# A change to a kernel

A Trainium2 kernel in Tile for eight cores. Each change is traced through the code before it is run; then its result is given, and at the end why.

## The inputs

From the reference program:

~~~python
kernel_name = 'mk_decoder_preln_d1_seqx_r4_9e4102'
~~~

The reference program's inputs, by name, type and shape, before any split over the cores:

~~~text
x: bfloat16 [4, 512, 512]
ctx_2048: bfloat16 [4, 512, 512]
L0_attn_W_qkv: bfloat16 [8192, 512]
L0_attn_W_z: bfloat16 [4096, 512]
L0_attn_W_b: bfloat16 [32, 512]
L0_attn_W_a: bfloat16 [32, 512]
L0_attn_conv_w: bfloat16 [8192, 1, 4]
L0_attn_dt_bias: bfloat16 [32]
L0_attn_A_log: bfloat16 [32]
L0_attn_norm_w: bfloat16 [128]
L0_attn_W_out: bfloat16 [512, 4096]
L0_ffn_w1: bfloat16 [2048, 512]
L0_ffn_w2: bfloat16 [512, 2048]
~~~

## The kernel

This version passes the check below.

~~~python
import concourse.bass as bass
from concourse import mybir
F32 = mybir.dt.float32
BF = mybir.dt.bfloat16
F16 = mybir.dt.float16
I32 = mybir.dt.int32
ET = mybir.EngineType
AF = mybir.ActivationFunctionType
ALU = mybir.AluOpType
AX = mybir.AxisListType
PSUM = bass.MemoryType.PSUM
DRAM = bass.MemoryType.DRAM
GRP = [list(range(8))]
def input_shard_spec():
    bt = ("core_a", "core_b")
    al = ("core_a", "core_b", "hbm")
    return {
        "x": (bt, None, None),
        "ctx_2048": (bt, None, None),
        "L0_attn_W_z": ("hbm", None),
        "L0_attn_W_b": ("hbm", None),
        "L0_attn_W_a": ("hbm", None),
        "L0_attn_dt_bias": ("hbm",),
        "L0_attn_A_log": ("hbm",),
        "L0_attn_W_out": (None, "hbm"),
        "L0_ffn_w1": (al, None),
        "L0_ffn_w2": (al, None),
    }
DBG = None
def dump(nc, name, ap):
    if DBG is not None and name in DBG:
        nc.sync.dma_start(out=DBG[name][:], in_=ap)
def bc(ap, axis, n):
    u = ap.unsqueeze(axis)
    sh = list(u.shape)
    sh[axis] = n
    return u.broadcast_to(sh)
def kernel(tc, ins, outs):
    nc = tc.nc
    x, ctx = ins["x"], ins["ctx_2048"]
    Wqkv, Wz = ins["L0_attn_W_qkv"], ins["L0_attn_W_z"]
    cw = ins["L0_attn_conv_w"]
    Wo = ins["L0_attn_W_out"]
    out = outs[0]
    V, A, P, G, S = nc.vector, nc.scalar, nc.tensor, nc.gpsimd, nc.sync
    from contextlib import ExitStack
    with ExitStack() as st:
        cst = st.enter_context(tc.tile_pool(name="cst", bufs=1))
        fx = st.enter_context(tc.tile_pool(name="fx", bufs=1))
        ov = st.enter_context(tc.tile_pool(name="ov", bufs=1))
        ps_pool = st.enter_context(tc.tile_pool(name="ps", bufs=8, space=PSUM))
        dr = st.enter_context(tc.tile_pool(name="dr", bufs=1, space=DRAM))
        def ps(shape, dt=F32):
            return ps_pool.tile(shape, dt, tag="ps", name="ps")
        sp = S.partition_id()
        shalf = sp % 2
        spart = S.snap((sp // 2) * 2 + (1 - shalf))
        vp = V.partition_id()
        vhalf = vp % 2
        voff = [V.snap(vhalf * 64), V.snap(64 - vhalf * 64)]
        vpart = V.snap((vp // 2) * 2 + (1 - vhalf))
        xt = ov.tile([128, 4, 512], BF, name="xt", offset=0)
        for i in range(4):
            S.dma_start(out=xt[:, i, :], in_=x[0, i * 128:(i + 1) * 128, :])
        wabT = ov.tile([128, 4, 32], BF, name="wabT", offset=7168)
        S.dma_start_transpose(out=wabT[:, :, 0:16], in_=ins["L0_attn_W_a"][:, :])
        S.dma_start_transpose(out=wabT[:, :, 16:32], in_=ins["L0_attn_W_b"][:, :])
        def wpiece(src):
            t = ov.tile([128, 4, 512], BF, name="wst", tag="wst", bufs=4, offset=7680)
            S.dma_start_transpose(out=t[:], in_=src)
            return t
        wsrc = [Wqkv[bass.ds(shalf * 1024 + 2048 + i * 512, 512), :] for i in range(2)]
        wsrc += [Wqkv[bass.ds(shalf * 1024 + i * 512, 512), :] for i in range(2)]
        wsrc += [Wqkv[bass.ds(shalf * 2048 + 4096 + i * 512, 512), :] for i in range(4)]
        wsrc += [Wz[i * 512:(i + 1) * 512, :] for i in range(4)]
        pieces = {}
        def need(i):
            if i < 12 and i not in pieces:
                pieces[i] = wpiece(wsrc[i])
        vecs = cst.tile([1, 32], BF, name="vecs")
        S.dma_start(out=vecs[:, 0:16], in_=ins["L0_attn_dt_bias"][:].unsqueeze(0))
        S.dma_start(out=vecs[:, 16:32], in_=ins["L0_attn_A_log"][:].unsqueeze(0))
        cwn = ov.tile([32, 512], BF, name="cwn", offset=6144)
        cwf = cw[:, :, :].rearrange("(r c) o k -> r (c o k)", c=128)
        S.dma_start(out=cwn[0:8, :], in_=cwf[bass.ds(shalf * 8, 8), :])
        S.dma_start(out=cwn[8:16, :], in_=cwf[bass.ds(shalf * 8 + 16, 8), :])
        S.dma_start(out=cwn[16:32, :], in_=cwf[bass.ds(shalf * 16 + 32, 16), :])
        need(0)
        nwc = cst.tile([128, 1], BF, name="nwc")
        S.dma_start(out=nwc[:], in_=ins["L0_attn_norm_w"][:].unsqueeze(1))
        need(1)
        w1, w2 = ins["L0_ffn_w1"], ins["L0_ffn_w2"]
        w1n = ov.tile([128, 2, 512], BF, name="w1n", offset=83712)
        S.dma_start(out=w1n[:], in_=w1[:, :].rearrange("(a p) f -> p a f", p=128))
        w2n = ov.tile([64, 2048], BF, name="w2n", offset=85760)
        S.dma_start(out=w2n[:], in_=w2[:, :])
        need(2)
        need(3)
        WoT = fx.tile([128, 16, 512], BF, name="WoT")
        S.dma_start_transpose(out=WoT[:], in_=Wo[:, :])
        ident = cst.tile([128, 128], BF, name="ident")
        G.memset(ident[:], 0.0)
        G.affine_select(out=ident[:], in_=ident[:], compare_op=ALU.not_equal, fill=1.0, base=0,
                        pattern=[[-1, 128]], channel_multiplier=1)
        nhalf = cst.tile([128, 4], F32, name="nhalf")
        G.memset(nhalf[:], -0.5)
        istk = cst.tile([128, 64], BF, name="istk")
        G.memset(istk[:], 0.0)
        for j in range(2):
            G.affine_select(out=istk[:], in_=istk[:], compare_op=ALU.not_equal, fill=1.0, base=-64 * j,
                            pattern=[[-1, 64]], channel_multiplier=1)
        istk2 = cst.tile([128, 64], BF, name="istk2")
        G.tensor_scalar(istk2[:], istk[:], 2.0, None, op0=ALU.mult)
        u128 = cst.tile([128, 128], F32, name="u128")
        G.memset(u128[:], 1.0)
        G.affine_select(out=u128[:], in_=u128[:], compare_op=ALU.is_ge, fill=0.0, base=0,
                        pattern=[[1, 128]], channel_multiplier=-1)
        onesf = cst.tile([128, 128], F32, name="onesf")
        G.memset(onesf[:], 1.0)
        strict = cst.tile([128, 128], BF, name="strict")
        G.memset(strict[:], 1.0)
        G.affine_select(out=strict[:], in_=strict[:], compare_op=ALU.is_gt, fill=0.0, base=0,
                        pattern=[[1, 128]], channel_multiplier=-1)
        low = cst.tile([128, 128], BF, name="low")
        G.memset(low[:], 0.0)
        G.affine_select(out=low[:], in_=low[:], compare_op=ALU.is_ge, fill=-30000.0, base=0,
                        pattern=[[1, 128]], channel_multiplier=-1)
        sel = cst.tile([80, 16], BF, name="sel")
        G.memset(sel[:], 0.0)
        for m in range(3):
            G.affine_select(out=sel[:], in_=sel[:], compare_op=ALU.not_equal, fill=1.0, base=-32 * m,
                            pattern=[[-1, 16]], channel_multiplier=1)
        ones = cst.tile([128, 128], BF, name="ones")
        G.memset(ones[:], 1.0)
        small = st.enter_context(tc.tile_pool(name="small", bufs=4))
        def ln_stats(src_list, n):
            mv = small.tile([128, 4, 2], F32, name="mv")
            for i, s_ in enumerate(src_list):
                bs = small.tile([128, V.BN_STATS_DIM], F32, name="bs")
                V.bn_stats(bs[:], s_)
                V.bn_aggr(mv[:, i, :], bs[:])
            ve = small.tile([128, 4], F32, name="ve")
            V.tensor_scalar(ve[:, 0:n], mv[:, 0:n, 1], 1e-5, None, op0=ALU.add)
            rs = small.tile([128, 4], F32, name="rs")
            G.tensor_tensor(rs[:, 0:n], ve[:, 0:n], nhalf[:, 0:n], op=ALU.pow)
            return mv, rs
        def rsqrt_steps(dst, src, np_, n, pool, its):
            xh = pool.tile([128, n], F32, name="rqx", bufs=1)
            t = pool.tile([128, n], F32, name="rqt", bufs=1)
            V.tensor_scalar(dst.bitcast(I32), src.bitcast(I32), -0.5, 1597463007.0, op0=ALU.mult, op1=ALU.add)
            V.tensor_scalar(xh[0:np_, :], src, -0.5, None, op0=ALU.mult)
            for _ in range(its):
                V.tensor_tensor(t[0:np_, :], dst, dst, op=ALU.mult)
                V.tensor_tensor(t[0:np_, :], t[0:np_, :], xh[0:np_, :], op=ALU.mult)
                yield
                V.scalar_tensor_tensor(dst, t[0:np_, :], 1.5, dst, op0=ALU.add, op1=ALU.mult)
            yield
        hT = ov.tile([128, 4, 512], BF, name="hT", offset=24064)
        mv, rs = ln_stats([xt[:, i, :] for i in range(4)], 4)
        for i in range(4):
            xn = ov.tile([128, 512], BF, name="xn", tag="xn", bufs=2, offset=4096)
            V.tensor_scalar(xn[:], xt[:, i, :], mv[:, i, 0:1], rs[:, i:i + 1], op0=ALU.subtract, op1=ALU.mult)
            pt = ps([128, 4, 128], BF)
            for k in range(4):
                P.transpose(pt[:, k, :], xn[:, k * 128:(k + 1) * 128], ident[:])
            A.activation(hT[:, :, i * 128:(i + 1) * 128], pt[:], AF.Copy)
        pcw = ps([128, 4, 32], BF)
        for k in range(4):
            P.transpose(pcw[:, k, :], cwn[:, k::4], ident[0:32, 0:32])
        wcol = cst.tile([128, 4, 32], BF, name="wcol")
        V.tensor_copy(wcol[:], pcw[:])
        g = cst.tile([128, 64], F32, name="g")
        lnb = cst.tile([128, 64], F32, name="lnb")
        Gc = cst.tile([128, 2, 64], F32, name="Gc")
        ghl = cst.tile([80, 512], BF, name="ghl")
        G.memset(ghl[:], 0.0)
        eg = cst.tile([128, 64], F32, name="eg")
        egc = cst.tile([128, 64], F32, name="egc")
        gsl = cst.tile([128, 64], F32, name="gsl")
        ksl = cst.tile([128, 64], F32, name="ksl")
        kse = cst.tile([128, 64], F32, name="kse")
        Db = fx.tile([128, 4, 16, 128], BF, name="Db")
        dtm = ov.tile([128, 2, 4, 4, 128], F32, name="dtm", offset=98304)
        def gates():
            pab = ps([128, 4, 32])
            for tt in range(4):
                for k in range(4):
                    P.matmul(pab[:, tt, :], lhsT=hT[:, k, tt * 128:(tt + 1) * 128], rhs=wabT[:, k, :],
                             start=(k == 0), stop=(k == 3))
            pvec = ps([128, 32])
            P.matmul(pvec[:], lhsT=ones[0:1, :], rhs=vecs[:], start=True, stop=True)
            vbc = cst.tile([128, 32], F32, name="vbc")
            V.tensor_copy(vbc[:, 0:16], pvec[:, 0:16])
            A.activation(vbc[:, 16:32], pvec[:, 16:32], AF.Exp)
            gx = ov.tile([128, 4, 32], F32, name="gx", offset=93952)
            V.tensor_tensor(gx[:, :, 0:16], pab[:, :, 0:16], bc(vbc[:, 0:16], 1, 4), op=ALU.add)
            V.tensor_scalar(gx[:, :, 16:32], pab[:, :, 16:32], -1.0, None, op0=ALU.mult)
            ga = ov.tile([128, 4, 32], F32, name="ga", offset=94464)
            V.scalar_tensor_tensor(ga[:], gx[:], -1.0, gx[:], op0=ALU.mult, op1=ALU.max)
            A.activation(ga[:], ga[:], AF.Exp, scale=-1.0)
            A.activation(ga[:], ga[:], AF.Ln, bias=1.0)
            yield
            spl = ov.tile([128, 4, 32], F32, name="spl", offset=94976)
            V.scalar_tensor_tensor(spl[:], gx[:], 0.0, ga[:], op0=ALU.max, op1=ALU.add)
            V.scalar_tensor_tensor(g[:].rearrange("p (a h) -> p a h", a=4), spl[:, :, 0:16], -1.0,
                                   bc(vbc[:, 16:32], 1, 4), op0=ALU.mult, op1=ALU.mult)
            V.tensor_scalar(lnb[:].rearrange("p (a h) -> p a h", a=4), spl[:, :, 16:32], -1.0, None, op0=ALU.mult)
            yield
            yield
            pGT = ps([16, 512])
            for tt in range(4):
                P.matmul(pGT[:, tt * 128:(tt + 1) * 128], lhsT=g[:, tt * 16:(tt + 1) * 16], rhs=u128[:],
                         start=True, stop=True)
            pG = ps([128, 2, 64])
            for i, m in enumerate([u128[:], onesf[:]]):
                P.matmul(pG[:, i, :], lhsT=m, rhs=g[:], start=True, stop=True)
            gt32 = ov.tile([16, 512], F32, name="gt32", offset=78592)
            V.tensor_copy(gt32[:], pGT[:])
            V.tensor_copy(ghl[0:16, :], gt32[:])
            gr1 = ov.tile([16, 512], F32, name="gr1", offset=80640)
            V.tensor_tensor(gr1[:], gt32[:], ghl[0:16, :], op=ALU.subtract)
            gm16 = ov.tile([16, 512], BF, name="gm16", offset=82688)
            V.tensor_copy(gm16[:], gr1[:])
            V.tensor_copy(ghl[32:48, :], gm16[:])
            V.tensor_tensor(ghl[64:80, :], gr1[:], gm16[:], op=ALU.subtract)
            V.tensor_copy(Gc[:], pG[:])
            yield
            yield
            V.tensor_tensor(gsl[:], Gc[:, 0, :], lnb[:], op=ALU.subtract)
            V.tensor_tensor(ksl[:], Gc[:, 1, :], gsl[:], op=ALU.subtract)
        def decay(tt):
            for q in range(4):
                pd = ps([128, 4, 128])
                P.matmul(pd[:], lhsT=ident[:], rhs=bc(low[:], 1, 4), start=True, stop=False)
                for hi in range(4):
                    h = q * 4 + hi
                    P.matmul(pd[:, hi, :], lhsT=sel[:, h:h + 1].broadcast_to([80, 128]),
                             rhs=ghl[:, tt * 128:tt * 128 + 128], start=False, stop=(hi == 3))
                c0 = tt * 16 + q * 4
                V.tensor_tensor(dtm[:, tt % 2, q, :, :], pd[:], bc(gsl[:, c0:c0 + 4], 2, 128), op=ALU.subtract)
                yield
        def decay_exps(pr_):
            for t_ in (2 * pr_, 2 * pr_ + 1):
                for hf in range(2):
                    A.activation(Db[:, t_, hf * 8:hf * 8 + 8, :].rearrange("p (a h) t -> p a h t", a=2),
                                 dtm[:, t_ % 2, 2 * hf:2 * hf + 2, :, :], AF.Exp)
        def gate_exps():
            A.activation(eg[:], Gc[:, 0, :], AF.Exp)
            A.activation(egc[:], Gc[:, 1, :], AF.Exp)
            A.activation(kse[:], ksl[:], AF.Exp)
        pay = ov.tile([128, 2048], BF, name="pay", offset=38912)
        pdr = dr.tile([128, 2048], BF, name="pdr")
        wdr = dr.tile([8, 128, 2048], BF, name="wdr")
        def quant(src, np_, n, sc, aoff, toff):
            sm = small.tile([128, 1], F32, name="qsm")
            V.tensor_reduce(sm[0:np_, :], src, axis=AX.X, op=ALU.add, apply_absolute_value=True)
            V.tensor_scalar(sc, sm[0:np_, :], 1.0 / n, 1e-5, op0=ALU.mult, op1=ALU.max)
            th = small.tile([128, 2], F32, name="qth")
            V.tensor_scalar(th[0:np_, 0:1], sc, 0.5, None, op0=ALU.mult)
            V.tensor_scalar(th[0:np_, 1:2], sc, -0.5, None, op0=ALU.mult)
            a = ov.tile([128, n], BF, name="qa%d" % aoff, offset=aoff)
            V.tensor_scalar(a[0:np_, :], src, th[0:np_, 1:2], None, op0=ALU.is_lt)
            t = ov.tile([128, n], BF, name="qt%d" % toff, offset=toff)
            V.scalar_tensor_tensor(t[0:np_, :], src, th[0:np_, 0:1], a[0:np_, :], op0=ALU.is_gt, op1=ALU.subtract)
            V.tensor_scalar(t[0:np_, :], t[0:np_, :], sc, None, op0=ALU.mult)
            return t
        def wquant():
            for a_ in range(2):
                sc = small.tile([128, 1], F32, name="wsc")
                t = quant(w1n[:, a_, :], 128, 512, sc[:], 89856 + a_ * 2048, 90880 + a_ * 2048)
                yield
                yield
                pt = ps([128, 4, 128], BF)
                for k in range(4):
                    P.transpose(pt[:, k, :], t[:, k * 128:(k + 1) * 128], ident[:])
                A.activation(pay[:, 0:1024].rearrange("p (k c) -> p k c", k=4)[:, :, a_ * 128:(a_ + 1) * 128], pt[:], AF.Copy)
                yield
            sc2 = small.tile([128, 1], F32, name="wsc2")
            t2 = quant(w2n[:, :], 64, 2048, sc2[0:64, :], 93952, 89856)
            yield
            yield
            yield
            for kg in range(4):
                pt = ps([128, 4, 64], BF)
                for kk in range(4):
                    k = kg * 4 + kk
                    P.transpose(pt[:, kk, :], t2[0:64, k * 128:(k + 1) * 128], ident[0:64, 0:64])
                A.activation(pay[:, 1024 + kg * 256:1024 + (kg + 1) * 256].rearrange("p (k c) -> p k c", k=4), pt[:], AF.Copy)
                yield
            S.dma_start(out=pdr[:], in_=pay[:])
            V.tensor_scalar(WoT[:].rearrange("p a b -> p (a b)"), WoT[:].rearrange("p a b -> p (a b)"), nwc[:], None,
                            op0=ALU.mult)
        kq = fx.tile([128, 8, 4, 256], BF, name="kq")
        vtok = fx.tile([128, 4, 16, 128], BF, name="vtok")
        def kk(j, tt):
            return kq[:, j, tt, 0:128]
        def qq(j, tt):
            return kq[:, j, tt, 128:256]
        kqp = [None, None]
        def pre_units(i, c, ct, res, dve_dg):
            w = pieces[i]
            pp = ps([128, 512])
            for k in range(4):
                P.matmul(pp[:], lhsT=w[:, k, c * 128:(c + 1) * 128], rhs=hT[:, k, :], start=(k == 0), stop=(k == 3))
            pre = ov.tile([128, 516], BF, name="pre", tag="pre", bufs=4, offset=28160)
            G.memset(pre[:, 0:4], 0.0)
            A.activation(pre[:, 4:516], pp[:], AF.Copy)
            dg = ov.tile([128, 4, 128], BF, name="dg", tag="dg", bufs=4, offset=34816)
            (V if dve_dg else G).tensor_tensor(dg[:], bc(ident[:], 1, 4), bc(wcol[:, :, ct], 2, 128), op=ALU.mult)
            res.append((pre, dg))
            yield
        def conv_qk(pre, dg, j, isk, sqs):
            pc = ps([128, 512])
            for k in range(4):
                P.matmul(pc[:], lhsT=dg[:, k, :], rhs=pre[:, k + 1:k + 513], start=(k == 0), stop=(k == 3))
            dst = kq[:, j, :, 0:128] if isk else kq[:, j, :, 128:256]
            A.activation(dst, pc[:].rearrange("p (a b) -> p a b", a=4), AF.Silu)
            sq = ov.tile([128, 4, 128], BF, name="sq", tag="sq", bufs=2, offset=32768)
            G.tensor_tensor(sq[:], dst, dst, op=ALU.mult)
            sqs.append((sq, j, isk))
            yield
        def norm_qk(sq, j, isk):
            sqf = sq[:].rearrange("p a b -> p (a b)")
            for tt in range(4):
                P.matmul(kqp[0 if isk else 1][:, tt, j:j + 1], lhsT=sqf[:, tt * 128:(tt + 1) * 128], rhs=ones[:, 0:1],
                         start=True, stop=True)
        def qk_stream(isk):
            res, sqs = [], []
            for n in range(8):
                i = (0 if isk else 2) + n // 4
                need(i)
                yield from pre_units(i, n % 4, n + (8 if isk else 0), res, isk)
                if n % 4 == 3:
                    need(i + 4)
                if n >= 1:
                    yield from conv_qk(*res[n - 1], n - 1, isk, sqs)
                if n >= 2:
                    norm_qk(*sqs[n - 2])
            yield from conv_qk(*res[7], 7, isk, sqs)
            norm_qk(*sqs[6])
            yield
            yield
            norm_qk(*sqs[7])
        def v_stream():
            res = []
            def conv(h):
                pre, dg = res[h]
                pc = ps([128, 4, 128])
                for tt in range(4):
                    for k in range(4):
                        s0 = tt * 128 + k + 1
                        P.matmul(pc[:, tt, :], lhsT=pre[:, s0:s0 + 128], rhs=dg[:, k, :],
                                 start=(k == 0), stop=(k == 3))
                A.activation(vtok[:, :, h, :], pc[:], AF.Silu)
                yield
            for h in range(16):
                i = 4 + h // 4
                need(i)
                yield from pre_units(i, h % 4, 16 + h, res, False)
                if h % 4 == 3:
                    need(i + 4)
                if h >= 1:
                    yield from conv(h - 1)
            yield from conv(15)
        szh = [None]
        def z_stream():
            szh[0] = ov.tile([128, 16, 512], BF, name="sz", offset=98304)
            for h in range(16):
                i = 8 + h // 4
                need(i)
                w = pieces[i]
                c = h % 4
                pp = ps([128, 512])
                for k in range(4):
                    P.matmul(pp[:], lhsT=w[:, k, c * 128:(c + 1) * 128], rhs=hT[:, k, :], start=(k == 0), stop=(k == 3))
                A.activation(szh[0][:, h, :], pp[:], AF.Silu)
                yield
        n2 = cst.tile([128, 32], F32, name="n2")
        n1 = cst.tile([128, 32], F32, name="n1")
        ka = cst.tile([128, 32], F32, name="ka")
        ks = cst.tile([128, 64], F32, name="ks")
        skn = cst.tile([128, 64], F32, name="skn")
        q2e = cst.tile([128, 32], F32, name="q2e")
        def knorms():
            k2c = cst.tile([128, 32], F32, name="k2c")
            V.tensor_scalar(k2c[:], kqp[0][:].rearrange("p a b -> p (a b)"), 1e-24, None, op0=ALU.max)
            for _ in rsqrt_steps(n1[:], k2c[:], 128, 32, cst, 3):
                pass
            V.tensor_tensor(n2[:], n1[:], n1[:], op=ALU.mult)
            V.tensor_tensor(ka[:], k2c[:], n1[:], op=ALU.mult)
        def kscales():
            def v3(t):
                return t.rearrange("p (b e) -> p b e", e=2)
            V.scalar_tensor_tensor(v3(skn[:]), v3(eg[:]), -1.0, bc(n1[:], 2, 2), op0=ALU.mult, op1=ALU.mult)
            V.tensor_tensor(v3(ks[:]), v3(kse[:]), bc(n2[:], 2, 2), op=ALU.mult)
        That = [fx.tile([128, 16, 128], BF, name="That%d" % i) for i in range(4)]
        PB = [slice(0, 64), slice(64, 128)]
        def zero_that():
            for t_ in range(4):
                G.memset(That[t_][64:128, :, 0:64], 0.0)
        def kqpart(tt):
            for jg in range(2):
                KQ = ov.tile([128, 4, 128], BF, name="KM", tag="KM", bufs=4, offset=74496)
                pk = ps([128, 4, 128])
                for jj in range(4):
                    j = jg * 4 + jj
                    P.matmul(pk[:, jj, :], lhsT=kk(j, tt), rhs=qq(j, tt), start=True, stop=True)
                c0 = tt * 8 + jg * 4
                V.tensor_tensor(KQ[:], pk[:], bc(n2[:, c0:c0 + 4], 2, 128), op=ALU.mult)
                d_ = Db[:, tt, jg * 8:jg * 8 + 8, :].rearrange("p (j e) t -> p j e t", e=2)
                V.tensor_tensor(d_, bc(KQ[:], 2, 2), d_, op=ALU.mult)
                yield
        def newton(tt, hh):
            h0 = hh * 8
            KM = ov.tile([128, 4, 128], BF, name="KM", tag="KM", bufs=4, offset=74496)
            pk = ps([128, 4, 128])
            for jj in range(4):
                j = hh * 4 + jj
                P.matmul(pk[:, jj, :], lhsT=kk(j, tt), rhs=kk(j, tt), start=True, stop=True)
            for jj in range(4):
                j = hh * 4 + jj
                V.scalar_tensor_tensor(KM[:, jj, :], pk[:, jj, :], n2[:, tt * 8 + j:tt * 8 + j + 1],
                                       strict[:], op0=ALU.mult, op1=ALU.mult)
            Ao = ov.tile([128, 8, 64], BF, name="Ao", tag="Ao", bufs=3, offset=56064)
            U12 = ov.tile([128, 8, 64], BF, name="U12", tag="U12", bufs=6, offset=47872)
            for dst, rows, c0 in ((Ao, PB[0], 0), (Ao, PB[1], 64), (U12, PB[0], 64)):
                V.tensor_tensor(dst[rows, :, :].rearrange("p (j e) t -> p j e t", e=2), bc(KM[rows, :, c0:c0 + 64], 2, 2),
                                Db[rows, tt, h0:h0 + 8, c0:c0 + 64].rearrange("p (j e) t -> p j e t", e=2), op=ALU.mult)
            R = ov.tile([128, 8, 64], BF, name="R", tag="R", bufs=6, offset=59136)
            V.tensor_tensor(R[:], bc(istk[:], 1, 8), Ao[:], op=ALU.subtract)
            yield
            pt = ps([128, 8, 64])
            for hi in range(8):
                for a in PB:
                    P.matmul(pt[a, hi, :], lhsT=Ao[a, hi, :], rhs=istk[a, :], start=True, stop=True)
            At = ov.tile([128, 8, 64], BF, name="At", tag="At", bufs=5, offset=65280)
            V.tensor_tensor(At[:], pt[:], bc(istk[:], 1, 8), op=ALU.add)
            yield
            for it in range(5):
                py = ps([128, 8, 64])
                for hi in range(8):
                    for a in PB:
                        P.matmul(py[a, hi, :], lhsT=R[a, hi, :], rhs=At[a, hi, :], start=True, stop=True)
                Z = ov.tile([128, 8, 64], BF, name="Z", tag="Z", bufs=4, offset=70400)
                V.tensor_tensor(Z[:], bc(istk2[:], 1, 8), py[:], op=ALU.subtract)
                yield
                pr = ps([128, 8, 64])
                for hi in range(8):
                    for a in PB:
                        P.matmul(pr[a, hi, :], lhsT=Z[a, hi, :], rhs=R[a, hi, :], start=True, stop=True)
                if it == 4:
                    pT = ps([128, 8, 64])
                    for hi in range(8):
                        P.matmul(pT[0:64, hi, :], lhsT=R[0:64, hi, :], rhs=Z[0:64, hi, :], start=True, stop=True)
                    RT = ov.tile([128, 8, 64], BF, name="RT", tag="RT", bufs=2, offset=54016)
                    A.activation(RT[0:64, :, :], pT[0:64, :, :], AF.Copy)
                R = ov.tile([128, 8, 64], BF, name="R", tag="R", bufs=6, offset=59136)
                A.activation(R[:], pr[:], AF.Copy)
                yield
            ka_ = bc(ka[:, tt * 8 + hh * 4:tt * 8 + hh * 4 + 4], 2, 2)
            for rows, c0 in ((PB[0], 0), (PB[1], 64)):
                G.tensor_tensor(That[tt][rows, h0:h0 + 8, c0:c0 + 64].rearrange("p (j e) t -> p j e t", e=2),
                                R[rows, :, :].rearrange("p (j e) t -> p j e t", e=2),
                                bc(ka_[rows, :, :], 3, 64), op=ALU.mult)
            pm = ps([128, 8, 64])
            for hi in range(8):
                P.matmul(pm[64:128, hi, :], lhsT=U12[0:64, hi, :], rhs=RT[0:64, hi, :], start=True, stop=True)
            M1 = U12
            A.activation(M1[64:128, :, :], pm[64:128, :, :], AF.Copy, scale=-1.0)
            yield
            px = ps([128, 8, 64])
            for hi in range(8):
                P.matmul(px[0:64, hi, :], lhsT=M1[64:128, hi, :], rhs=R[64:128, hi, :], start=True, stop=True)
            V.tensor_tensor(That[tt][0:64, h0:h0 + 8, 64:128].rearrange("p (j e) t -> p j e t", e=2),
                            px[0:64, :, :].rearrange("p (j e) t -> p j e t", e=2),
                            bc(ka_[0:64, :, :], 3, 64), op=ALU.mult)
            yield
        Kst = [None] * 4
        def prep(tt):
            Ks = ov.tile([128, 16, 128], BF, name="Ks", tag="Ks", bufs=2, offset=78592)
            Kst[tt] = Ks
            for jg in range(2):
                pk = ps([128, 4, 128])
                for jj in range(4):
                    P.matmul(pk[:, jj, :], lhsT=kk(jg * 4 + jj, tt), rhs=ident[:], start=True, stop=True)
                c0 = tt * 16 + jg * 8
                V.tensor_tensor(Ks[:, jg * 8:jg * 8 + 8, :].rearrange("p (j e) c -> p j e c", e=2),
                                bc(pk[:], 2, 2),
                                bc(ks[:, c0:c0 + 8].rearrange("p (j e) -> p j e", e=2), 3, 128), op=ALU.mult)
                yield
        def step(gen):
            try:
                next(gen)
                return True
            except StopIteration:
                return False
        def seq(*gs):
            for g_ in gs:
                yield from g_
        with tc.manual_schedule(engines={ET.PE, ET.Activation, ET.DVE, ET.Pool}):
            kqp[0] = ps([128, 4, 8])
            ga_, kk_ = seq(gates(), decay(0), decay(1)), qk_stream(True)
            step(ga_)
            step(kk_)
            step(kk_)
            zero_that()
            while True:
                a_ = step(ga_)
                b_ = step(kk_)
                b_ = step(kk_) or b_
                if not (a_ or b_):
                    break
            gate_exps()
            decay_exps(0)
            knorms()
            kscales()
            kqp[1] = ps([128, 4, 8])
            def fill_c():
                yield from qk_stream(False)
                V.tensor_scalar(q2e[:], kqp[1][:].rearrange("p a b -> p (a b)"), 1e-24, 1e-6, op0=ALU.max, op1=ALU.mult)
                yield from v_stream()
                yield from z_stream()
            def side():
                yield from decay(2)
                yield from decay(3)
                decay_exps(1)
                yield
                for t_ in (0, 1, 2):
                    while newt_done[t_] < 2:
                        yield
                    yield from kqpart(t_)
                    if t_ < 2:
                        yield from prep(t_)
                while newt_done[3] < 2:
                    yield
                yield from kqpart(3)
            fill = fill_c()
            wq = wquant()
            for e in range(8):
                step(fill)
                if e in (2, 4, 6):
                    step(wq)
            chains = []
            sd = side()
            newt_done = [0] * 4
            rnd, nxt = 0, 0
            while nxt < 8 or chains:
                if nxt < 8 and rnd >= 2.7 * nxt:
                    chains.append((nxt // 2, newton(nxt // 2, nxt % 2)))
                    nxt += 1
                for ch in list(chains):
                    if not step(ch[1]):
                        chains.remove(ch)
                        newt_done[ch[0]] += 1
                for _ in range(2):
                    step(fill)
                step(sd)
                if rnd > 4:
                    step(wq)
                rnd += 1
            while True:
                a_ = step(fill)
                b_ = step(wq)
                c_ = step(sd)
                if not (a_ or b_ or c_):
                    break
        sz = szh[0]
        dump(nc, "Db", Db[:])
        with tc.collective(replica_groups=GRP, shared_outs=[wdr[:]], sems=1) as cc:
            inc = cc.remote_dma_broadcast_einops(wdr[:], pdr[:], remote_sem=cc.sems[0], repeat="R p f -> S R p f")
            cc.wait_inc(cc.sems[0], inc, acquire=[wdr[:]], expected_ns=16000)
        wE = ov.tile([128, 8, 2048], BF, name="wE", offset=0)
        St = [ov.tile([128, 4, 128], BF, name="St%d" % i, offset=38912 + i * 1024) for i in range(4)]
        Sd = [ov.tile([128, 4, 128], BF, name="Sd%d" % i, offset=43008 + i * 1024) for i in range(4)]
        xnA = fx.tile([128, 512], BF, name="xnA")
        xnB = fx.tile([128, 512], BF, name="xnB")
        xns = [xnA, xnB]
        x2s = [ov.tile([128, 512], F32, name="x2_0", offset=73472), ov.tile([128, 512], F32, name="x2_1", offset=36864)]
        og = dr.tile([8, 128, 512], BF, name="og")
        evd = [dr.tile([8, 64, 512], BF, name="evd%d" % i) for i in range(2)]
        x1s, cxs, vTs = [None] * 2, [None] * 4, [None] * 4
        def e_units(c, q, Es):
            E = ov.tile([128, 4, 128], BF, name="E", tag="E", bufs=6, offset=90880)
            Eq = None
            if c > 0:
                c0 = c * 16 + q * 4
                pk = ps([128, 4, 128])
                for jj in range(2):
                    P.matmul(pk[:, 2 * jj:2 * jj + 2, :], lhsT=kk(q * 2 + jj, c),
                             rhs=St[q][:, 2 * jj:2 * jj + 2, :], start=True, stop=True)
                V.tensor_tensor(E[:], pk[:], bc(skn[:, c0:c0 + 4], 2, 128), op=ALU.mult)
                Eq = ov.tile([128, 4, 128], BF, name="Eq", tag="Eq", bufs=4, offset=86784)
                pk = ps([128, 4, 128])
                for jj in range(2):
                    P.matmul(pk[:, 2 * jj:2 * jj + 2, :], lhsT=qq(q * 2 + jj, c),
                             rhs=St[q][:, 2 * jj:2 * jj + 2, :], start=True, stop=True)
                for hi in range(4):
                    A.activation(Eq[:, hi, :], pk[:, hi, :], AF.Copy, scale=eg[:, c0 + hi:c0 + hi + 1])
            Es.append((E, Eq))
        def d_units(c, q, Es):
            E = Es[q][0]
            pq = ps([128, 4, 128])
            for hi in range(4):
                h = q * 4 + hi
                P.matmul(pq[:, hi, :], lhsT=That[c][:, h, :], rhs=vtok[:, c, h, :], start=True, stop=(c == 0))
                if c > 0:
                    P.matmul(pq[:, hi, :], lhsT=That[c][:, h, :], rhs=E[:, hi, :], start=False, stop=True)
            A.activation(E[:], pq[:], AF.Copy)
        def u_units(c, q, Es):
            if c == 3:
                return
            pS = ps([128, 4, 128])
            for hi in range(4):
                P.matmul(pS[:, hi, :], lhsT=Kst[c][:, q * 4 + hi, :], rhs=Es[q][0][:, hi, :], start=True, stop=True)
            if c > 0:
                V.tensor_tensor(St[q][:], Sd[q][:], pS[:], op=ALU.add)
            else:
                V.tensor_copy(St[q][:], pS[:])
            if c < 2:
                col = (c + 1) * 16 + q * 4
                G.tensor_tensor(Sd[q][:], St[q][:], bc(egc[:, col:col + 4], 2, 128), op=ALU.mult)
        def o_units(c, q, Es):
            po = ps([128, 4, 128])
            for hi in range(4):
                h = q * 4 + hi
                P.matmul(po[:, hi, :], lhsT=Es[q][0][:, hi, :], rhs=Db[:, c, h, :], start=True, stop=(c == 0))
                if c > 0:
                    P.matmul(po[:, hi, :], lhsT=Es[q][1][:, hi, :], rhs=ident[:], start=False, stop=True)
            d = sz[:, q * 4:q * 4 + 4, c * 128:c * 128 + 128]
            V.tensor_tensor(d, po[:], d, op=ALU.mult)
        def finish_tt(tt):
            i, p_ = tt // 2, tt % 2
            own = slice(64 * p_, 64 * p_ + 64)
            oth = slice(64 - 64 * p_, 128 - 64 * p_)
            if p_ == 0:
                x1s[i] = ov.tile([128, 512], F32, name="x1", tag="x1", bufs=2, offset=69376)
            x1 = x1s[i]
            xo = ov.tile([128, 512], BF, name="xo", offset=77568)
            S.dma_start(out=xo[own, :], in_=x[0, bass.ds(shalf * 64 + 128 * tt, 64), :])
            us = vtok[:, tt, :, :]
            for q in range(4):
                A.activation(us[:, q * 4:q * 4 + 4, :], sz[:, q * 4:q * 4 + 4, tt * 128:tt * 128 + 128], AF.Square)
                if q % 2:
                    yield
            prs = ps([128, 16])
            for h in range(16):
                P.matmul(prs[:, h:h + 1], lhsT=us[:, h, :], rhs=ones[:, 0:1], start=True, stop=True)
            rr = small.tile([128, 16], F32, name="rr", bufs=1)
            V.scalar_tensor_tensor(rr[:].rearrange("p (j e) -> p j e", e=2), prs[:].rearrange("p (j e) -> p j e", e=2),
                                   1.0 / 128, bc(q2e[:, tt * 8:tt * 8 + 8], 2, 2), op0=ALU.mult, op1=ALU.add)
            rp = small.tile([128, 16], F32, name="rp", bufs=1)
            yield from rsqrt_steps(rp[:], rr[:], 128, 16, small, 2)
            rt = small.tile([128, 16], BF, name="rt", bufs=1)
            V.tensor_copy(rt[:], rp[:])
            yield
            prt = ps([16, 128], BF)
            P.transpose(prt[:], rt[:], ident[:])
            rb = small.tile([16, 128], BF, name="rb", bufs=1)
            A.activation(rb[:], prt[:], AF.Copy)
            yield
            for q in range(4):
                pb = ps([128, 4, 128])
                for hi in range(4):
                    h = q * 4 + hi
                    P.matmul(pb[:, hi, :], lhsT=ident[0:16, h:h + 1].broadcast_to([16, 128]), rhs=rb[:],
                             start=True, stop=True)
                for jc in range(2):
                    c0 = tt * 128 + jc * 64
                    yv = kq[:, 2 * q:2 * q + 2, tt, :].rearrange("p j (e t) -> p j e t", e=2)
                    V.tensor_tensor(yv[:, :, :, bass.ds(voff[jc ^ p_], 64)],
                                    pb[:, :, jc * 64:jc * 64 + 64].rearrange("p (j e) t -> p j e t", e=2),
                                    sz[:, q * 4:q * 4 + 4, c0:c0 + 64].rearrange("p (j e) t -> p j e t", e=2), op=ALU.mult)
                yield
            pO = ps([128, 512])
            for h in range(16):
                P.matmul(pO[:], lhsT=kq[:, h // 2, tt, (h % 2) * 128:(h % 2) * 128 + 128], rhs=WoT[:, h, :],
                         start=(h == 0), stop=(h == 15))
                if h % 4 == 3 and h < 15:
                    yield
            snd = ov.tile([128, 512], BF, name="snd", offset=75520)
            A.activation(snd[own, :], pO[oth, :], AF.Copy)
            V.tensor_tensor(x1[own, :], pO[own, :], xo[own, :], op=ALU.add)
            yield
            ev = vtok[own, 0:2, :, :].rearrange("p a b c -> p (a b c)").rearrange("p (r f) -> p r f", r=8)
            dst = evd[p_][:] if i == 0 else ev
            with tc.collective(replica_groups=GRP, shared_outs=[dst], sems=1) as cc:
                inc = cc.remote_dma_broadcast_einops(dst, snd[own, :], remote_sem=cc.sems[0], repeat="R p f -> S R p f" if i == 0 else "R p f -> S p R f")
                cc.wait_inc(cc.sems[0], inc, acquire=[dst], expected_ns=5500)
            if i == 0:
                evs = ov.tile([128, 512], BF, name="evs", offset=97024)
                S.dma_start(out=evs[own, :], in_=evd[p_][bass.ds(spart, 1), :, :].rearrange("a p f -> p (a f)"))
                recv[tt] = evs[own, :]
            else:
                recv[tt] = ev[:, bass.ds(vpart, 1), :].rearrange("p a f -> p (a f)")
            yield
        recv = [None] * 4
        tail = []
        def tail_const():
            G.memset(xnA[64:128, :], 0.0)
            G.memset(xnB[0:64, :], 0.0)
        def ctx_load(tt):
            i, p_ = tt // 2, tt % 2
            own = slice(64 * p_, 64 * p_ + 64)
            row = 64 - 64 * p_
            if i == 0:
                cx = fx.tile([128, 512], BF, name="cx%d" % p_)
                vT = fx.tile([128, 4, 66], BF, name="vT%d" % p_)
            else:
                cx = ov.tile([128, 512], BF, name="cy%d" % p_, offset=90880 + 1024 * p_)
                vT = ov.tile([128, 4, 66], BF, name="vU%d" % p_, offset=92928 + 544 * p_)
                xns.append(ov.tile([128, 512], BF, name="xnC%d" % p_, offset=86784 + 1024 * p_))
                G.memset(xns[tt][row:row + 64, :], 0.0)
            cxs[tt], vTs[tt] = cx, vT
            G.memset(cx[row:row + 64, :], 0.0)
            G.memset(cx[row:row + 1, :], 1.0)
            S.dma_start(out=cx[own, :], in_=ctx[0, bass.ds(shalf * 64 + 128 * tt, 64), :])
            if i == 0:
                yield
                yield
            pt = ps([128, 4, 64], BF)
            for k in range(4):
                P.transpose(pt[:, k, :], cx[own, k * 128:(k + 1) * 128], ident[own, own])
            G.memset(vT[:, :, 64:66], 1.0)
            V.tensor_copy(vT[:, :, 0:64], pt[:])
            yield
        def xattn(tt):
            i, p_ = tt // 2, tt % 2
            own = slice(64 * p_, 64 * p_ + 64)
            row = 64 - 64 * p_
            xn_ = xns[tt]
            while recv[tt] is None:
                yield
            for _ in range(0 if tail else 6):
                yield
            x1 = x1s[i]
            cx, vT = cxs[tt], vTs[tt]
            V.tensor_tensor(x1[own, :], x1[own, :], recv[tt], op=ALU.add)
            bs = small.tile([128, V.BN_STATS_DIM], F32, name="bs")
            mv = small.tile([128, 2], F32, name="xmv")
            V.bn_stats(bs[own, :], x1[own, :])
            V.bn_aggr(mv[own, :], bs[own, :])
            ve = small.tile([128, 1], F32, name="xve")
            V.tensor_scalar(ve[own, :], mv[own, 1:2], 1e-5, None, op0=ALU.add)
            rs = small.tile([128, 1], F32, name="xrs")
            G.tensor_tensor(rs[own, :], ve[own, :], nhalf[own, 0:1], op=ALU.pow)
            yield
            V.tensor_scalar(xn_[own, :], x1[own, :], mv[own, 0:1], rs[own, :], op0=ALU.subtract, op1=ALU.mult)
            yield
            mx = small.tile([128, 4], F32, name="mx")
            for m in range(4):
                pS = ps([128, 512])
                P.matmul(pS[:], lhsT=xn_[own, m * 128:(m + 1) * 128], rhs=cx[own, :], start=True, stop=True)
                V.reduce_max(mx[:, m:m + 1], pS[:], axis=AX.X)
                if m % 2:
                    yield
            mxb = small.tile([128, 4], BF, name="mxb")
            V.tensor_scalar(mxb[:], mx[:], -1.0, None, op0=ALU.mult)
            yield
            pm = ps([128, 512], BF)
            for m in range(4):
                P.transpose(pm[row:row + 1, m * 128:(m + 1) * 128], mxb[:, m:m + 1], ident[:])
            A.activation(xn_[row:row + 1, :], pm[row:row + 1, :], AF.Copy)
            yield
            yield
            eT = ov.tile([128, 4, 512], BF, name="eT", tag="eT", bufs=2, offset=47872)
            for n in range(4):
                pS = ps([128, 512])
                P.matmul(pS[:], lhsT=cx[:, n * 128:(n + 1) * 128], rhs=xn_[:], start=True, stop=True)
                A.activation(eT[:, n, :], pS[:], AF.Exp, scale=0.125)
                if n % 2:
                    yield
            pr = ps([128, 4, 128])
            for m in range(4):
                for n in range(4):
                    P.matmul(pr[:, m, 0:65], lhsT=eT[:, n, m * 128:(m + 1) * 128], rhs=vT[:, n, 0:65],
                             start=(n == 0), stop=(n == 3))
            rc = small.tile([128, 4], F32, name="rc")
            V.reciprocal(rc[:], pr[:, :, 64])
            rT = ov.tile([128, 4, 64], BF, name="rT", offset=38912 if tt == 2 else 47104)
            V.tensor_tensor(rT[:], pr[:, :, 0:64], bc(rc[:], 2, 64), op=ALU.mult)
            yield
            yield
            px = ps([128, 512])
            for m in range(4):
                P.matmul(px[own, m * 128:(m + 1) * 128], lhsT=rT[:, m, :], rhs=ident[:], start=True, stop=True)
            V.tensor_tensor(x2s[i][own, :], x1[own, :], px[own, :], op=ALU.add)
            yield
        def ffn(i):
            x2 = x2s[i]
            mv, rs = ln_stats([x2[:]], 1)
            yield
            xn3 = ov.tile([128, 512], F32, name="xn3", offset=56064)
            V.tensor_scalar(xn3[:], x2[:], mv[:, 0, 0:1], rs[:, 0:1], op0=ALU.subtract, op1=ALU.mult)
            def aq(mx_):
                sc = small.tile([128, 3], F32, name="aqs")
                V.tensor_scalar(sc[:, 2:3], mx_, 1.0 / 127.0, 1e-5 / 127.0, op0=ALU.mult, op1=ALU.max)
                V.reciprocal(sc[:, 1:2], sc[:, 2:3])
                return sc
            am = small.tile([128, 1], F32, name="am")
            V.tensor_reduce(am[:], xn3[:], axis=AX.X, op=ALU.max, apply_absolute_value=True)
            sc = aq(am[:])
            xq = ov.tile([128, 512], F16, name="xq", offset=58112)
            V.tensor_scalar(xq[:], xn3[:], sc[:, 1:2], 1536.0, op0=ALU.mult, op1=ALU.add)
            xi = ov.tile([128, 512], BF, name="xi", offset=59136)
            V.tensor_scalar(xi[:], xq[:], -1536.0, 127.0, op0=ALU.add, op1=ALU.min)
            for _ in range(2):
                yield
            pt = ps([128, 4, 128], BF)
            for k in range(4):
                P.transpose(pt[:, k, :], xi[:, k * 128:(k + 1) * 128], ident[:])
            xiT = ov.tile([128, 4, 128], BF, name="xiT", offset=60160)[:] if i == 0 else kq[:].rearrange("p a b c -> p (a b c)")[:, 4096:4608].rearrange("p (a b) -> p a b", a=4)
            A.activation(xiT, pt[:], AF.Copy)
            yield
            yield
            gl = ov.tile([128, 2048], BF, name="gl", offset=61184)[:] if i == 0 else kq[:].rearrange("p a b c -> p (a b c)")[:, 0:2048]
            gm = small.tile([128, 4], F32, name="gm")
            for n in range(4):
                ph = ps([128, 512])
                for k in range(4):
                    P.matmul(ph[:], lhsT=xiT[:, k, :], rhs=wE[:, 2 * n:2 * n + 2, k * 256:(k + 1) * 256],
                             start=(k == 0), stop=(k == 3))
                A.activation(gl[:, n * 512:(n + 1) * 512], ph[:],
                             AF.Gelu_apprx_tanh, scale=sc[:, 2:3])
                V.tensor_reduce(gm[:, n:n + 1], gl[:, n * 512:(n + 1) * 512], axis=AX.X, op=ALU.max,
                                apply_absolute_value=True)
                yield
                yield
            gmm = small.tile([128, 1], F32, name="gmm")
            V.reduce_max(gmm[:], gm[:], axis=AX.X)
            s2 = aq(gmm[:])
            giT = ov.tile([128, 16, 128], BF, name="giT", offset=32768)[:] if i == 0 else kq[:].rearrange("p a b c -> p (a b c)")[:, 2048:4096].rearrange("p (a b) -> p a b", a=16)
            for n in range(4):
                gq = ov.tile([128, 512], F16, name="gq", tag="gq", bufs=2, offset=65280)
                V.tensor_scalar(gq[:], gl[:, n * 512:(n + 1) * 512], s2[:, 1:2], 1536.0, op0=ALU.mult, op1=ALU.add)
                gi = ov.tile([128, 512], BF, name="gi", tag="gi", bufs=2, offset=67328)
                V.tensor_scalar(gi[:], gq[:], -1536.0, 127.0, op0=ALU.add, op1=ALU.min)
                yield
                pt = ps([128, 4, 128], BF)
                for k in range(4):
                    P.transpose(pt[:, k, :], gi[:, k * 128:(k + 1) * 128], ident[:])
                A.activation(giT[:, n * 4:n * 4 + 4, :], pt[:], AF.Copy)
            yield
            pf = ps([128, 512])
            for k in range(16):
                P.matmul(pf[:], lhsT=giT[:, k, :], rhs=wE[:, :, 1024 + k * 64:1024 + (k + 1) * 64],
                         start=(k == 0), stop=(k == 15))
                if k % 4 == 3 and k < 15:
                    yield
            ob = ov.tile([128, 512], BF, name="ob", offset=76544)
            V.scalar_tensor_tensor(ob[:], pf[:], s2[:, 2:3], x2[:], op0=ALU.mult, op1=ALU.add)
            yield
            dst = og[:] if i == 0 else vtok[:, 2:4, :, :].rearrange("p a b c -> p (a b c)").rearrange("p (r f) -> p r f", r=8)
            with tc.collective(replica_groups=GRP, shared_outs=[dst], sems=1) as cc:
                inc = cc.remote_dma_broadcast_einops(dst, ob[:], remote_sem=cc.sems[0],
                                                     repeat="R p f -> S R p f" if i == 0 else "R p f -> S p R f")
                cc.wait_inc(cc.sems[0], inc, acquire=[dst], expected_ns=6000)
            for p_ in range(2):
                o = out[:, :, :].rearrange("b (t h p) f -> t b h p f", h=2, p=64)[2 * i + p_]
                if i == 0:
                    S.dma_start(out=o, in_=og[:, 64 * p_:64 * p_ + 64, :].rearrange("(b h) p f -> b h p f", h=2))
                else:
                    for h_ in range(2):
                        S.dma_start(out=o[:, h_, :, :].rearrange("b p f -> p b f"), in_=dst[64 * p_:64 * p_ + 64, h_::2, :])
            yield
        queue = []
        def wait_units(n):
            for _ in range(n):
                yield
        def f(n=2):
            for _ in range(n):
                for g_ in list(queue):
                    if not step(g_):
                        queue.remove(g_)
        def emit_chunk(c):
            Es = []
            e_units(c, 0, Es)
            e_units(c, 1, Es)
            f(1)
            e_units(c, 2, Es)
            d_units(c, 0, Es)
            f(1)
            e_units(c, 3, Es)
            d_units(c, 1, Es)
            u_units(c, 0, Es)
            f(1)
            d_units(c, 2, Es)
            u_units(c, 1, Es)
            o_units(c, 0, Es)
            f(1)
            d_units(c, 3, Es)
            u_units(c, 2, Es)
            o_units(c, 1, Es)
            f(2)
            u_units(c, 3, Es)
            o_units(c, 2, Es)
            f(2)
            o_units(c, 3, Es)
            f(2)
        with tc.manual_schedule(engines={ET.PE, ET.Activation, ET.DVE, ET.Pool}):
            tail_const()
            S.dma_start(out=wE[:], in_=wdr[:].rearrange("s p f -> p s f"))
            for c in range(4):
                if c == 1:
                    queue.append(finish_tt(0))
                    queue.append(seq(ctx_load(0), ctx_load(1), prep(2)))
                if c == 2:
                    queue.append(prep(3))
                    queue.append(finish_tt(1))
                    queue.append(xattn(0))
                if c == 3:
                    fin2 = finish_tt(2)
                    queue.insert(0, fin2)
                    late = xattn(1)
                    queue.append(late)
                emit_chunk(c)
        tail.append(True)
        rest = [g_ for g_ in queue if g_ is not late]
        for g_ in rest + [ctx_load(2), ctx_load(3), finish_tt(3)]:
            for _ in g_:
                pass
        queue = [late, seq(wait_units(3), xattn(2)), seq(wait_units(6), xattn(3), ffn(1)),
                 seq(wait_units(12), ffn(0))]
        while queue:
            f(1)
~~~

## The check

Each version is built for the chip and then run in the instruction-level simulator with its race detector on. The run must end, and the outputs must be finite and agree with the reference within bounds. A version can fail by a data race, a semaphore race, a deadlock, NaN or inf, wrong values, a read of memory that it has not written, or a refusal by the build. The simulator fills memory that was never written with NaN and refuses most reads of bytes that still belong to an earlier tile. Tile gives a tile its slot at its first write; tiles of one tag take their slots in the order in which the code first writes them, while other ready work may be reordered; a deadlock over slots is found when the kernel is built.

## Change 1, to the kernel above

~~~diff
--- before.py
+++ after.py
@@ -695,6 +695,8 @@
             yield
         recv = [None] * 4
         tail = []
+        gate = []
+        exps = [False] * 4
         def tail_const():
             G.memset(xnA[64:128, :], 0.0)
             G.memset(xnB[0:64, :], 0.0)
@@ -727,9 +729,9 @@
             i, p_ = tt // 2, tt % 2
             own = slice(64 * p_, 64 * p_ + 64)
             row = 64 - 64 * p_
+            while recv[tt] is None or tt >= len(xns):
+                yield
             xn_ = xns[tt]
-            while recv[tt] is None:
-                yield
             for _ in range(0 if tail else 6):
                 yield
             x1 = x1s[i]
@@ -769,6 +771,7 @@
                 A.activation(eT[:, n, :], pS[:], AF.Exp, scale=0.125)
                 if n % 2:
                     yield
+            exps[tt] = True
             pr = ps([128, 4, 128])
             for m in range(4):
                 for n in range(4):
@@ -812,6 +815,8 @@
             A.activation(xiT, pt[:], AF.Copy)
             yield
             yield
+            if i == 0:
+                yield from gate[0]()
             gl = ov.tile([128, 2048], BF, name="gl", offset=61184)[:] if i == 0 else kq[:].rearrange("p a b c -> p (a b c)")[:, 0:2048]
             gm = small.tile([128, 4], F32, name="gm")
             for n in range(4):
@@ -906,7 +911,8 @@
                 if c == 2:
                     queue.append(prep(3))
                     queue.append(finish_tt(1))
-                    queue.append(xattn(0))
+                    x0_ = xattn(0)
+                    queue.append(x0_)
                 if c == 3:
                     fin2 = finish_tt(2)
                     queue.insert(0, fin2)
@@ -914,11 +920,15 @@
                     queue.append(late)
                 emit_chunk(c)
         tail.append(True)
-        rest = [g_ for g_ in queue if g_ is not late]
-        for g_ in rest + [ctx_load(2), ctx_load(3), finish_tt(3)]:
-            for _ in g_:
-                pass
-        queue = [late, seq(wait_units(3), xattn(2)), seq(wait_units(6), xattn(3), ffn(1)),
-                 seq(wait_units(12), ffn(0))]
+        rest = [g_ for g_ in queue if g_ is not late and g_ is not fin2]
+        def until_done(g_):
+            while g_ in queue:
+                yield
+        def until_exp():
+            while not exps[3]:
+                yield
+        gate.append(until_exp)
+        queue = [fin2, finish_tt(3)] + rest + [seq(ctx_load(2), ctx_load(3)), late, seq(wait_units(6), xattn(2)),
+                                               seq(xattn(3), ffn(1)), seq(until_done(late), *[until_done(g_) for g_ in rest], ffn(0))]
         while queue:
             f(1)
~~~

### Trace

1. Hunks in order.
- Adds the Python lists `gate` and `exps`; no device memory.
- `xattn`: `xn_ = xns[tt]` moves below a wait that also needs `tt < len(xns)`.
- `xattn`: sets `exps[tt] = True` after the four `eT` exponentials.
- `ffn`: for i == 0, `yield from gate[0]()` before `gl`.
- Chunk 2: names the generator `x0_`.
- Tail: fin2, finish_tt(3), `rest`, the context loads, `late`, xattn(2), xattn(3)+ffn(1) and ffn(0) now interleave round by round. Touched tags: `xo`, `snd`, `eT`, `rT`, `xn3`/`xq`/`xi`, `gq`/`gi`, `ob`, the `small` tags, `ps`; also `kq`, `vtok` and the collectives.

2. State at the tail. Each chunk calls f for 1+1+1+1+2+2+2 = 10 rounds. `finish_tt` has 16 yields: 2 (squares), 3 (rsqrt), 1, 1, 4 (yv), 3 (pO), 1 (snd), 1 (recv). finish_tt(0) takes 10 steps in chunk 1 and sets `recv[0]` in round 6 of chunk 2. xattn(0) spends five of its six delay yields there, and one in chunk 3. Rounds 2 to 10 of chunk 3 then give nine of its 12 later yields, so it stands just before `exps[0] = True`. finish_tt(1) sets `recv[1]` in chunk 3 round 6 and ends in round 7; `late` has spent five of six delay yields. fin2 is at yield 10. So `queue = [fin2, xattn(0), late]` and `rest = [xattn(0)]`.

3. Tail rounds by hand.
- fin2: R1 last yv, R2–R4 pO, R5 snd and x1 add, R6 collective and `recv[2]`, R7 ends.
- finish_tt(3): R1, R2 squares, R3–R5 rsqrt, R6 rt, R7 rb, R8–R11 yv, R12–R14 pO, R15 snd, R16 `recv[3]`, R17 ends.
- xattn(0): R1 rT, R3 x2 half, R4 ends.
- ctx_load(2) runs in R1 and ctx_load(3) in R2.
- late: R2 body, R9/R10 eT, R11 rT, R13 x2 half, R14 ends.
- xattn(2): six waits, body at R7, eT R14/R15, rT R16, x2 R18.
- xattn(3): body at R16, eT R23/R24, R25 `exps[3]` and rT, R27 x2; ffn(1) starts in R28.
- ffn(0): starts in R14, gate reached in R19, released in R25.

4. Could `xns[2]` be out of range, or a context tile be missing? ctx_load(2) appends in R1 and ctx_load(3) in R2, in that order, giving indices 2 and 3. xattn(2) is first entered in R7, and xattn(3) holds on `recv[3] is None or tt >= len(xns)`. `cxs` and `vTs` are set in the same steps. `xns[0]` and `xns[1]` exist from the start. Closed.

5. Can the Python loop spin for ever? `until_done(late)` tests the rebound closure `queue`, and `late` is removed in R14 before ffn(0) is stepped. `x0_` left in R4. `until_exp` waits for `exps[3]`, set in R25 by a generator that does not depend on ffn(0). `gate.append(until_exp)` precedes the first `f(1)` of the tail. The loop ends.

6. Does ffn(0) read a half-written x2? `x2s[0][0:64]` is written by xattn(0) in R3 and `x2s[0][64:128]` by late in R13; ln_stats reads in R14. ffn(1) reads `x2s[1]` from R28, after R18 and R27. Closed.

7. finish_tt(3) now writes `xo` (one slot at 77568) in R1, while fin2 reads its own `xo` in R5: `V.tensor_tensor(x1[own, :], pO[own, :], xo[own, :]`. Is there a slot cycle? The DMA into the new `xo` waits for fin2's add. Its only consumer is the add in R15. The add in R5 needs fin2's pO matmuls and its already loaded xo, none of which reads the new xo.

8. A subtler path: the `cx` DMA of ctx_load(2) comes after that xo DMA on the sync engine, and its transposes into a `ps` tile in R1 precede fin2's pO, whose `ps` tile is first written in R2. If the sync queue held the `cx` DMA behind the blocked xo DMA, a circle would form: pO behind the transposes, the transposes behind cx, cx behind xo, xo behind fin2's add. The tail stands outside `tc.manual_schedule`, and the sync engine is in no manual engine set. The xo first write is not ready until its slot is released, while the `cx` DMA has another tag and is ready once `E` is free after chunk 3, so it can be placed first. Tag order does not bind the `cx` DMA to xo. No true dependency closes the circle.

9. Other single-slot tags between fin2 and finish_tt(3): `rr`, `rp`, `rqx`, `rqt` are rewritten from R3, `rt` in R6 and `rb` in R7; fin2's last rb read is R1. `snd` is written R5, read by the collective in R6, and rewritten in R15. Closed.

10. Address overlaps in `ov`. `cy0`/`cy1`, `vU` (90880 to 94000) and `xnC` (86784 to 88832) sit on `E` and `Eq`, last read in chunk 3. `eT` ends at 56064 where `xn3` starts; `gl` is 61184–65280, gq/gi end at 69376 where x1 starts. `giT` of ffn(0) is 32768–36864, between wE and `x2_1`. The rT of xattn(2) at 38912 lies on St0, last read in chunk 3. eT use in order is xattn(0) (read R1), late (R9–R11), xattn(2) (R14–R16), xattn(3) (R23–R25): two slots suffice. Closed.

11. ffn(0) against ffn(1). ffn(0) uses xn3/xq/xi in R15 and transposes xi in R17; ffn(1) writes them in R29. gelu parts of ffn(0) run R25, R27, R29, R31; its gq/gi run R33–R37, those of ffn(1) start R41. `aqs` is made four times (R15, R29, R33, R41) with four slots. `ob` is written R41, sent R42, rewritten R49. Closed.

12. Shared big buffers. ffn(1) puts xiT, gl and giT into `kq` from R31; finish_tt(3)'s last pO read of kq is in R15. The destination `vtok[:, 2:4]` of ffn(1) is used near R50, after the squares read in R3. `ev` in `vtok[own, 0:2]` follows all uses of token tiles 0 and 1. Every core issues fin2, fin3, ffn(0), ffn(1) collectives in one program order, each with its own `wait_inc` and `acquire`. Tile orders the local readers and writers.

13. PSUM: eight `ps` slots. Only pO (R2–R5, R12–R15) and pf (R38–R41, R46–R49) live across yields; other ps tiles are consumed in the step that fills them. No accumulation starts in a bank while another is open there, so no `first_mm` clears an open group's bits, which the Trainium skill page on PSUM warns about. Closed.

14. Weighing: no stale read, missing write or overlap was found. The riskiest access is the early `xo` DMA of finish_tt(3), closed because its only reader is the R15 add and the `cx` DMA may be placed ahead of it; a slot deadlock at build would be the failure if that placement did not happen. The expected outcome is a pass.

Verdict before the run: it passes the check (chance of passing: 85 in 100).

### Result

The version deadlocked.

~~~text
concourse.bass_interp.DeadlockException: Deadlock detected!
Tile xo_4540 (needed by I-4541, InstDMACopy from kernel.py::639) is waiting for a slot of tag 'offset=77568 bytes=1024 bufs=1 align_bytes=32' of pool 'ov' (bufs=1); all of that tag's slots are held by xo_4286.
If the tiles on a line above must be live at the same time, raise bufs= for their tag or give some of them another tag.
If tiles on the same bytes must be live at the same time, give one of them other bytes, for example with offset= or a larger ring window.
Core 0, ins I-4571, InstDMACopy from kernel.py::718 deadlocked waiting for instruction I-4541, InstDMACopy from kernel.py::639 to start in instruction I-4571
Core 0, ins I-4573, InstMatmult from kernel.py::724 deadlocked waiting for instruction I-4571, InstDMACopy from kernel.py::718 to complete in instruction I-4573
Core 0, ins I-4574, InstMatmult from kernel.py::724 deadlocked waiting for instruction I-4571, InstDMACopy from kernel.py::718 to complete in instruction I-4574
Core 0, ins I-4574, InstMatmult from kernel.py::724 deadlocked waiting for instruction I-4573, InstMatmult from kernel.py::724 to start in instruction I-4574
Core 0, ins I-4575, InstMatmult from kernel.py::724 deadlocked waiting for instruction I-4573, InstMatmult from kernel.py::724 to start in instruction I-4575
Core 0, ins I-4576, InstMatmult from kernel.py::724 deadlocked waiting for instruction I-4573, InstMatmult from /opt
~~~

## Trying a fix

Step 8 walked this circle but wrongly let the `cx` DMA pass: I-4571 (line 718) waits for `xo` DMA I-4541 (639) to start, and I-4573 (724) for I-4571. `xo_4286` at 77568 stays held until fin2's add. Token tile 3's `xo` needs bytes already free.

~~~diff
--- before.py
+++ after.py
@@ -636,5 +636,5 @@
                 x1s[i] = ov.tile([128, 512], F32, name="x1", tag="x1", bufs=2, offset=69376)
             x1 = x1s[i]
-            xo = ov.tile([128, 512], BF, name="xo", offset=77568)
+            xo = ov.tile([128, 512], BF, name="xo", offset=78592 if tt == 3 else 77568)
             S.dma_start(out=xo[own, :], in_=x[0, bass.ds(shalf * 64 + 128 * tt, 64), :])
             us = vtok[:, tt, :, :]
~~~

The new `xo` takes 78592 to 79616, inside the first `Ks` slot, whose last reads are the `u_units` matmuls of chunk 2; no later tile uses those bytes. Its DMA then waits only for work before the tail, so the `cx` DMAs, transposes and pO can proceed. `snd`, `rr`, `rb` and `ob` are rewritten only after their earlier readers. The remaining risk is a second fault hidden in the long interleaved tail. Chance of passing: 84 in 100.

The patched version passed the check.

The run confirms that separate bytes for token tile 3's `xo` remove the slot wait, and it met no second fault; the patched version was not run on a chip. The patch cures the fault for the check. It keeps the interleaved tail and adds no order between fin2 and `finish_tt(3)`, giving up only the shared `xo` bytes.

## Why change 1 failed

The deciding rule comes from the message: a later DMA on the sync engine was held until the slot-blocked one started. Tiles of one tag are first written in code order, which keeps fin2's `pO` behind the transposes' `ps` tile. Before the change, fin2 was run to its end first, then both context loads, and only then `finish_tt(3)`, so the slot's release stood ahead of its next load.

On a chip. The build stops while the instructions are being ordered, so no program exists and nothing reaches a chip.

The trace in hindsight. Step 8 drew the exact circle and then dismissed it: "the `cx` DMA has another tag and is ready once `E` is free after chunk 3, so it can be placed first." That assumed free reordering on the sync engine because it is in no set of `manual_schedule` and the tail lies outside that block. Nothing printed promised that the `cx` DMA would overtake the blocked one. Step 7 tested only the direct readers of the new `xo`, and step 14 repeated the assumption.

The count in steps 2 and 3 that puts fin2's add in R5 holds, so the slot is still taken when both loads are issued. The patched version leaves that schedule in place and changes only the bytes.

To carry over. When interleaving two generators that load the same single-slot tile by DMA, follow what stands behind the blocked load on its issuing engine: if a later DMA there is held until the blocked one starts, as the message shows here, and feeds work on any engine that the slot's release waits for, count it as a deadlock.
